# A change to a kernel

A Trainium2 kernel in raw Bass. Each change is traced through the code before it is run; then its result is given, and at the end why.

## The inputs

From the reference program:

~~~python
kernel_name = 'mk_flamingo_gated_d2_seqx_r4_d0dbe0'
~~~

The reference program's inputs, by name, type and shape:

~~~text
x: float32 [4, 512, 512]
ctx_512: float32 [4, 512, 128]
g_xattn: float32 [2]
g_ffn: float32 [2]
L0_ffn_w_gate: float32 [512, 8]
L0_ffn_w_gate_up: float32 [8, 512, 512]
L0_ffn_w_down: float32 [8, 256, 512]
L0_ffn_w_sh_gate_up: float32 [512, 2048]
L0_ffn_w_sh_down: float32 [1024, 512]
L1_ffn_gate_w: float32 [512, 32]
L1_ffn_wg: float32 [32, 512, 192]
L1_ffn_wu: float32 [32, 512, 192]
L1_ffn_wd: float32 [32, 192, 512]
L1_ffn_sg: float32 [512, 384]
L1_ffn_su: float32 [512, 384]
L1_ffn_sd: float32 [384, 512]
~~~

## The kernel

This version passes the check below. Parts that the changes do not touch are left out, as marked.

~~~python
from contextlib import ExitStack
import concourse.bass as bass
from concourse import mybir
ALU = mybir.AluOpType
ACT = mybir.ActivationFunctionType
AX = mybir.AxisListType
F32 = mybir.dt.float32
F32R = mybir.dt.float32r
I32 = mybir.dt.int32
P = 128
B, S, H = 4, 512, 512
TOK = B * S
TT = TOK // P
TPB = S // P
QH, KVH = 32, 8
D = H // QH
G = QH // KVH
KVD = KVH * D
EPS = 1e-5
UNITS = B * KVH
RING = 8
LAG_MAX, LAG_NEG, LAG_EXP, LAG_OUT = 1, 2, 3, 4
SLOTS = TPB * G
PAIR = 2 * D
# ... lines 25 to 32 stand in the diff
        order += [("max", 2 * d), ("max", 2 * d + 1)]
        order += [("turn", 0)] * (d == TURN_AT) + [("q", 0)] * (d == TURN_Q_AT and k % 2)
    return [(k, *entry) for entry in order]
RING_ORDER = [entry for k in range(KVH) for entry in ring_order(k)]
RING_BANK = {entry: i % 3 for i, entry in enumerate(RING_ORDER)}
def make_attention(nc, layer, t):
    x = t["x"]
    with ExitStack() as ctx:
        def sb(name, shape, dt=F32):
            return ctx.enter_context(nc.sbuf_tensor(f"{name}_{layer}", shape, dt))
        def sem(name):
            return t["sem"]("attn_" + name)
        score_ps = ctx.enter_context(nc.psum_tensor(f"score_ps_{layer}", [P, 2, 2, S], F32))
        ring_ps = ctx.enter_context(nc.psum_tensor(f"ring_ps_{layer}", [P, 3, S], F32))
        out_ps = ctx.enter_context(nc.psum_tensor(f"out_ps_{layer}", [P, S], F32))
        xh = sb("xh", [P, TPB, 2, KVH, PAIR])
        ctx_tok = sb("ctx_tok", [P, TT, KVD])
        ctx_T = sb("ctx_T", [P, 2, TOK])
        k_hi, k_lo = sb("k_hi", [P, 2, TOK], F32R), sb("k_lo", [P, 2, TOK], F32R)
        v_ones = sb("v_ones", [P, RING, TPB, 32])
        stats, mean_var, rstd, minus_half = t["stats"], t["mean_var"], t["rstd"], t["minus_half"]
        gate_raw = sb("gate_raw", [P, 2])
        gate = t["gates"]
        q_raw = sb("q_raw", [P, 2, S])
        q_hi, q_lo = sb("q_hi", [P, 2, 2, S], F32R), sb("q_lo", [P, 2, 2, S], F32R)
        no_max = sb("no_max", [P // 4, 2, S])
        q_turned = sb("q_turned", [P, RING, 2, S], F32R)
        k_turned = sb("k_turned", [P, RING, S], F32R)
        maxima = sb("maxima", [P, 2, SLOTS])
        max_parts = sb("max_parts", [P, 2, 2 * SLOTS], F32R)
        max_rows = sb("max_rows", [2 * SLOTS, 2, P], F32R)
# ... lines 64 to 70 stand in the diff
        x_first, x_loaded = [sem(f"x_first_{c}") for c in range(TPB)], [sem(f"x_loaded_{b}") for b in range(B)]
        ln_stats, ln_var, ln_rstd, ln_done = sem("ln_stats"), sem("ln_var"), sem("ln_rstd"), sem("ln_done")
        gate_ready, pool_set, filled = sem("gate_ready"), sem("pool_set"), sem("filled")
        k_hi_made, k_lo_made, v_gated, v_ready = sem("k_hi_made"), sem("k_lo_made"), sem("v_gated"), sem("v_ready")
        q_turns, q_copied, q_hi_made, q_split = sem("q_turns"), sem("q_copied"), sem("q_hi_made"), sem("q_split")
        second_q = sem("second_q")
        placed = [sem("placed_even"), sem("placed_odd")]
        max_scored, max_taken = sem("max_scored"), sem("max_taken")
        max_hi, max_split, max_turned, max_copied = sem("max_hi"), sem("max_split"), sem("max_turned"), sem("max_copied")
# ... lines 80 to 85 stand in the diff
                for k in range(KVH):
                    step(b, k)
            for k in range(LAG_OUT):
                step(B, k)
        def stage(b, k, lag):
            if isinstance(b, int) and not 0 <= b * KVH + k - lag < UNITS:
                return None
            return b * KVH + (k - lag)
        def batch_head(b, k, lag):
            return b + (k - lag) // KVH, (k - lag) % KVH
        def past(b, k, n):
            return not isinstance(b, int) or b * KVH + k >= n
        def turn_of(b, k):
            if k % 2 == 0 or b * KVH + k + 3 >= UNITS:
                return None
            return b * (KVH // 2) + (k + 3) // 2
        def max_place(b, k, i):
            lag, n = LAG_MAX - (i + AHEAD) // SLOTS, (i + AHEAD) % SLOTS
            return lag, n, stage(b, k, lag)
        def ring(k, what, i=0):
            return ring_ps[:, RING_BANK[k, what, i], :]
        block = ctx.enter_context(nc.Block())
        @block.sync
        def _(sp):
            def load_ctx_T(b):
                sp.dma_start(ctx_T[:, :, b * S:(b + 1) * S], t["ctx_T"][:, :, b * S:(b + 1) * S]).then_inc(ctx_T_loaded[b], 16)
            def load_x(b):
                sp.dma_start(x[:, b * TPB:(b + 1) * TPB, :],
                             t["x_rows"][b * S:(b + 1) * S, :].rearrange("(n p) d -> p n d", p=P)).then_inc(x_loaded[b], 16)
            for c in range(TPB):
                sp.dma_start(x[:, c, :], t["x_rows"][c * P:(c + 1) * P, :]).then_inc(x_first[c], 16)
            load_ctx_T(0)
            sp.dma_start(ctx_tok[:], t["ctx"].rearrange("b (n p) d -> p (b n) d", p=P)).then_inc(ctx_loaded, 16)
            def place(b, k):
                if stage(b, k, 0) is None:
                    return
                sp.wait_ge(k_lo_made, 2 * b + 2)
                sp.nop(nofuse=True)
                if past(b, k, RING):
                    sp.wait_ge(scored, b * (2 * TPB * KVH) + 2 * TPB * (k - RING + 1))
                    sp.nop(nofuse=True)
                if past(b, k, 2):
                    sp.wait_ge(placed[k % 2], b * (16 * PLACES * KVH // 2) + 16 * PLACES * (k // 2))
                    sp.nop(nofuse=True)
                half, rows = k // 4, slice((k % 4) * PAIR, (k % 4 + 1) * PAIR)
                for part, src in ((0, k_hi), (1, k_lo), (2, k_hi)):
                    sp.dma_start(k_turned[part:P:4, k, :].bitcast(F32), src[rows, half, bass.ds(b * S, S)].bitcast(F32)
# ... lines 133 to 135 left out
                sp.nop(nofuse=True)
                if (b, k) == (0, 0):
                    sp.wait_ge(second_q, 2)
                sp.nop(nofuse=True)
                for part, src in ((0, q_hi), (1, q_hi), (2, q_lo)):
                    sp.dma_start(q_turned[part:P:4, k, :, :].bitcast(F32), src[rows, half, :, :].bitcast(F32)
                                 ).then_inc(placed[k % 2], 16)
            def place_max(b, k):
                if (u := stage(b, k, LAG_NEG)) is None:
                    return
                par, slot = (k - LAG_NEG) % 2, (k - LAG_NEG) % RING
                sp.wait_ge(max_copied, u + 1)
                for part in range(2):
                    sp.dma_start(q_turned[3 + 4 * part:P:64, slot, :, :].bitcast(F32),
                                 max_rows[part * SLOTS:(part + 1) * SLOTS, par, :].bitcast(F32)).then_inc(max_placed[par], 16)
# ... lines 151 to 159 left out
        def _(pool):
# ... lines 161 to 165 left out
            pool.memset(v_ones[:, :, :, D:D + 1], 1.0).then_inc(pool_set, 1)
            pool.memset(pick[:], 0.0).then_inc(picked, 1)
            pool.wait_ge(picked, 1)
            pool.affine_select(out=pick[:], in_=pick[:], compare_op=ALU.not_equal, fill=1.0, base=0,
                               pattern=[[-P // G, G], [-1, USED]], channel_multiplier=1).then_inc(picked, 1)
# ... lines 171 to 173 left out
                pool.wait_ge(ln_var, n + b + 1)
                pool.tensor_tensor(out=rstd[:, tiles], in0=mean_var[:, tiles, 1], in1=minus_half[:, tiles], op=ALU.pow
                                   ).then_inc(ln_rstd, 1)
            def put_v(b, k):
                if (u := stage(b, k, LAG_MAX)) is None:
                    return
                bb, g = batch_head(b, k, LAG_MAX)
                if past(b, k, LAG_MAX + RING):
                    pool.wait_ge(pv_done, TPB * u + (TPB - TPB * RING))
                    pool.nop(nofuse=True)
                pool.tensor_copy(v_ones[:, (k - LAG_MAX) % RING, :, 0:D], ctx_tok[:, bass.ds(bb * TPB, TPB), g * D:(g + 1) * D]
                                 ).then_inc(v_ready, 1)
            def split_max(b, k):
                if (u := stage(b, k, LAG_NEG)) is None:
                    return
                par = (k - LAG_NEG) % 2
                pool.wait_ge(max_taken, SLOTS * u + SLOTS)
                if past(b, k, LAG_NEG + 2):
                    pool.wait_ge(max_turned, u + (-1))
                pool.nop(nofuse=True)
                pool.tensor_copy(max_parts[:, par, 0:SLOTS], maxima[:, par, :]).then_inc(max_hi, 1)
                pool.wait_ge(max_hi, u + 1)
                pool.nop(nofuse=True)
                pool.tensor_tensor(out=max_parts[:, par, SLOTS:2 * SLOTS], in0=maxima[:, par, :],
                                   in1=max_parts[:, par, 0:SLOTS].bitcast(F32), op=ALU.subtract).then_inc(max_split, 1)
            def split_q(b, k):
                if (turn := turn_of(b, k)) is None:
                    return
                pair, half = (k + 3) // 2 % 2, (k + 3) // 4 % 2
                pool.wait_ge(q_copied, turn + 1)
                if past(b, k, 5):
                    for par in range(2):
                        pool.wait_ge(placed[par], b * (16 * PLACES * KVH // 2) + 32 * PLACES * ((k + 3) // 4 - 1))
                        pool.nop(nofuse=True)
                pool.nop(nofuse=True)
                pool.tensor_copy(q_hi[:, half, pair, :], q_raw[:, pair, :]).then_inc(q_hi_made, 1)
                pool.wait_ge(q_hi_made, max(1, turn))
                pool.nop(nofuse=True)
                pool.tensor_tensor(out=q_lo[:, half, pair, :], in0=q_raw[:, pair, :], in1=q_hi[:, half, pair, :].bitcast(F32),
                                   op=ALU.subtract).then_inc(q_split, 1)
            def add_x(b, k):
                if (u := stage(b, k, LAG_OUT)) is None:
# ... lines 216 to 222 stand in the diff
            root(0)
            split_q(-1, 5)
            pool.wait_ge(ctx_loaded, 16)
            pool.wait_ge(gate_ready, 1)
            pool.tensor_scalar(ctx_tok[:], ctx_tok[:], gate[:, 0:1], None, ALU.mult).then_inc(v_gated, 1)
            def step(b, k):
                if k == 3 and b < B - 1:
                    root(b + 1)
                split_max(b, k)
                if isinstance(b, int) and b == 0 and k == LAG_MAX:
                    pool.wait_ge(v_gated, 1)
                put_v(b, k)
                split_q(b, k)
                add_x(b, k)
                if isinstance(b, int) and b == B and k >= 1:
                    root(k - 1, B)
            steps(step)
        @block.tensor
        def _(pe):
            ident, ident_r = t["ident"], t["ident_r"]
            def ring_bank_free(b, k, what, i=0):
                at = RING_ORDER.index((k, what, i))
                for back in range(1, len(RING_ORDER)):
                    k0, what, i = RING_ORDER[at - back]
                    if RING_BANK[k0, what, i] != RING_BANK[RING_ORDER[at]]:
                        continue
                    b0, k0 = (b, k0) if back <= at else (b, k0 - KVH)
                    if isinstance(b0, int) and b0 * KVH + k0 < -KVH:
                        return
                    if what == "max":
                        _, n, u = max_place(b0, k0, i)
                        if u is not None:
                            return pe.wait_ge(max_taken, SLOTS * u + n + 1)
                    elif what == "turn":
                        if (u := stage(b0, k0, LAG_OUT)) is not None:
                            pe.wait_ge(out_read, u + 1)
                        if (u := stage(b0, k0, LAG_NEG)) is not None:
                            pe.wait_ge(max_copied, u + 1)
                        if u is not None or stage(b0, k0, LAG_OUT) is not None:
                            return
                    elif -3 <= b0 * KVH + k0 < UNITS - 3:
                        return pe.wait_ge(q_copied, b0 * (KVH // 2) + (k0 + 3) // 2 + 1)
            def turn_q(b, k):
                if (turn := turn_of(b, k)) is None:
# ... lines 267 to 270 left out
                for c in range(TPB):
                    mm = pe.transpose(ring(k, "q")[:, c * P:(c + 1) * P],
                                      xh[:, c, pair, first:first + 4, :].rearrange("p u e -> p (u e)"), ident[:])
                mm.then_inc(q_turns, 1)
            def turn_max(b, k):
                if (u := stage(b, k, LAG_NEG)) is None:
                    return
                pe.wait_ge(max_split, u + 1)
                ring_bank_free(b, k, "turn")
                pe.transpose(ring(k, "turn")[0:2 * SLOTS, SLOTS * USED:SLOTS * USED + P].bitcast(F32R),
                             max_parts[:, (k - LAG_NEG) % 2, :], ident_r[:]).then_inc(max_turned, 1)
            def turn_out(b, k):
                if (u := stage(b, k, LAG_OUT)) is None:
                    return
                pe.wait_ge(out_copied, u + 1)
                if stage(b, k, LAG_NEG) is None:
                    ring_bank_free(b, k, "turn")
                if isinstance(b, int) and u == 0:
                    pe.wait_ge(picked, 2)
                for c in range(TPB):
                    mm = pe.matmul(ring(k, "turn")[:, c * G * USED:(c + 1) * G * USED], out_rows[:, c * P:(c + 1) * P],
                                   pick[:].rearrange("p h e -> p (h e)"), start=True, stop=True)
                mm.then_inc(out_turned, 1)
            def head_rows(a):
                return slice(64 * a, 64 * a + 64)
            def score_for_max(b, k, i):
                lag, n, u = max_place(b, k, i)
                if u is None:
                    return
                slot, par = (k - lag) % RING, (k - lag) % 2
                c, h = n // G, n % G
                if n == 0:
                    pe.wait_ge(placed[par], 16 * PLACES * ((u + 2 - par) // 2) if isinstance(u, int) else
                               b * (16 * PLACES * KVH // 2) + 16 * PLACES * ((k - lag) // 2 + 1))
                ring_bank_free(b, k, "max", i)
                rows = head_rows(h % 2)
                pe.matmul(ring(k, "max", i), q_turned[rows, slot, h // 2, c * P:(c + 1) * P],
                          k_turned[rows, slot, :], start=True, stop=True).then_inc(max_scored, 1)
            def score_for_exp(b, k, c, pair, a):
                lag, c = (LAG_EXP, c) if c < TPB else (LAG_EXP - 1, 0)
                if (u := stage(b, k, lag)) is None:
                    return
                slot, par = (k - lag) % RING, (k - lag) % 2
                n = 2 * c + pair
                if n == 0 and a == 1:
                    pe.wait_ge(max_placed[par], 16 * u + (32 if par == 0 else 16))
                if a == 1 and (past(b, k, lag + 1) or n >= 2):
                    pe.wait_ge(exped, 2 * TPB * u + (n - 1))
                rows = head_rows(a)
                mm = pe.matmul(score_ps[:, pair, a, :], k_turned[rows, slot, c * P:(c + 1) * P],
                               q_turned[rows, slot, pair, :], start=True, stop=True)
                if a == 0:
                    mm.then_inc(scored, 1)
            def probs_times_v(b, k, c):
                if (u := stage(b, k, LAG_EXP)) is None:
                    return
                if c == 0:
                    pe.wait_ge(v_ready, u + 1)
                    if past(b, k, LAG_EXP + 1):
                        pe.wait_ge(out_copied, u + 0)
                pe.wait_ge(exped, 2 * TPB * u + 2 * c + 2)
                for h in range(G):
                    mm = pe.matmul(out_ps[32 * h:32 * h + 32, :], v_ones[:, (k - LAG_EXP) % RING, c, :],
                                   probs[:, c % 2, h // 2, h % 2, :], start=(c == 0), stop=(c == TPB - 1))
                mm.then_inc(pv_done, 1)
            turn_q(-1, 5)
            turn_q(-1, 7)
            def step(b, k):
                for d in range(SLOTS // 2):
                    c, pair = d // 2, d % 2
                    score_for_max(b, k, 2 * d)
                    score_for_exp(b, k, c + 1, pair, 1)
                    score_for_exp(b, k, c + 1, pair, 0)
                    score_for_max(b, k, 2 * d + 1)
                    if pair == 1:
                        probs_times_v(b, k, c)
                    if d == TURN_AT:
                        turn_max(b, k)
                        turn_out(b, k)
                    if d == TURN_Q_AT:
                        turn_q(b, k)
            steps(step)
        @block.scalar
        def _(act):
            for i, g in enumerate((t["g_xattn"], t["g_ffn"])):
                act.dma_start(gate_raw[:, i:i + 1], g[layer:layer + 1].rearrange("(a n) -> a n", a=1).to_broadcast([P, 1])
                              ).then_inc(gate_loaded, 16)
            act.wait_ge(gate_loaded, 32)
            act.activation(gate[:], gate_raw[:], ACT.Tanh).then_inc(gate_ready, 1)
            def round_k(b):
                act.wait_ge(ctx_T_loaded[b], 16)
                act.activation(k_hi[:, :, b * S:(b + 1) * S], ctx_T[:, :, b * S:(b + 1) * S], ACT.Copy).then_inc(k_hi_made, 1)
            def copy_q(b, k):
                if (turn := turn_of(b, k)) is None:
                    return
                act.wait_ge(q_turns, turn + 1)
                if turn == 3:
                    act.wait_ge(second_q, 2)
# ... lines 369 to 374 stand in the diff
                act.wait_ge(scored, 2 * TPB * u + 2 * c + pair + 1)
                if past(b, k, LAG_EXP + 1) or c >= 2:
                    act.wait_ge(pv_done, TPB * u + (c - 1))
                act.activation(probs[:, c % 2, pair, :, :], score_ps[:, pair, :, :], ACT.Exp,
                               scale=float(D) ** -0.5).then_inc(exped, 1)
            def copy_out(b, k):
                if (u := stage(b, k, LAG_OUT)) is None:
                    return
                act.wait_ge(pv_done, TPB * u + TPB)
                if past(b, k, LAG_OUT + 1):
                    act.wait_ge(out_turned, u + 0)
                act.activation(out_rows[:], out_ps[:], ACT.Copy).then_inc(out_copied, 1)
            def step(b, k):
                if b == 0 and k in (2, 4, 6):
                    round_k(k // 2)
                for n in range(2 * TPB):
# ... lines 391 to 396 stand in the diff
            copy_q(-1, 5)
            copy_q(-1, 7)
            steps(step)
        @block.vector
        def _(dve):
            def moments_of_tile(b, c):
                i = b * TPB + c
                dve.bn_stats(stats[:, i, :], x[:, i, :]).then_inc(ln_stats, 1)
            def moments_of_batch(b, n=0):
                dve.wait_ge(ln_stats, 2 * TPB * (n + b) + TPB)
                for i in range(b * TPB, (b + 1) * TPB):
                    dve.bn_aggr(mean_var[:, i, :], stats[:, i, :]).then_inc(ln_stats, 1)
                dve.wait_ge(ln_stats, 2 * TPB * (n + b) + 2 * TPB)
                var = mean_var[:, b * TPB:(b + 1) * TPB, 1]
                dve.tensor_scalar(var, var, EPS, None, ALU.add).then_inc(ln_var, 1)
            def normalize(b, c):
                tile = slice(b * TPB + c, b * TPB + c + 1) if isinstance(b, int) else bass.ds(b * TPB + c, 1)
                dve.tensor_scalar(xh[:, c, :, :, :].rearrange("p a u e -> p u a e"),
                                  x[:, tile, :].rearrange("p t (u a e) -> p (t u) a e", u=KVH, a=2),
                                  mean_var[:, tile, 0:1].rearrange("p a o -> p (a o)"), rstd[:, tile],
                                  ALU.subtract, ALU.mult).then_inc(ln_done, 1)
            def next_batch(b, k, n):
                c, rest = divmod(n, 4)
                if b + 1 >= B or rest:
                    return
                if k == 2:
                    if c == 0:
                        dve.wait_ge(x_loaded[b + 1], 16)
                    moments_of_tile(b + 1, c)
                elif k == 3 and c == 0:
                    moments_of_batch(b + 1)
                elif k == 3 and c < TPB - 1:
                    split_k(b + 1, c - 1)
                elif k == KVH // 2:
                    if c == 0:
                        dve.wait_ge(ln_rstd, b + 2)
                        dve.wait_ge(q_turns, b * (KVH // 2) + KVH // 2)
                    normalize(b + 1, c)
            def split_k(b, half):
                dve.wait_ge(k_hi_made, b + 1)
                cols = slice(b * S, (b + 1) * S)
                dve.tensor_tensor(k_lo[:, half, cols], ctx_T[:, half, cols], k_hi[:, half, cols].bitcast(F32), ALU.subtract
                                  ).then_inc(k_lo_made, 1)
            def split_second_q():
                dve.wait_ge(q_copied, 2)
                dve.tensor_copy(q_hi[:, 0, 1, :], q_raw[:, 1, :]).then_inc(second_q, 1)
                dve.wait_ge(second_q, 1)
                dve.tensor_tensor(q_lo[:, 0, 1, :], q_raw[:, 1, :], q_hi[:, 0, 1, :].bitcast(F32), ALU.subtract).then_inc(second_q, 1)
            for c in range(TPB):
                dve.wait_ge(x_first[c], 16)
                moments_of_tile(0, c)
            moments_of_batch(0)
            dve.wait_ge(ln_rstd, 1)
            for c in range(TPB):
                normalize(0, c)
            for half in range(2):
                split_k(0, half)
            split_second_q()
            def take_max(b, k, i):
                lag, n, u = max_place(b, k, i)
                if u is None:
                    return
                par, c, h = (k - lag) % 2, n // G, n % G
                if n == 0 and past(b, k, lag + 2):
                    dve.wait_ge(max_split, u + (-1))
# ... lines 462 to 489 stand in the diff
                    for c in range(TPB):
                        moments_of_tile(k - 1, c)
# ... lines 492 to 500 stand in the diff
SCHED = P + 8
PRODUCTS = ((0, 0), (0, 1), (1, 0))
SOFT_SEMS = ("gathered_a", "gathered_b", "accumulated_a", "accumulated_b")
def make_ffn(nc, layer, t):
    x, gate = t["x"], t["gates"][:, 1:2]
    E, F, FS, K = t["E"], t["F"], t["FS"], t["K"]
    HC = H // P
    FC = FS // P
    FK = 2
    FW = F // FK
    NBK = 2
    ROWS = TOK + P
    PAIRS = TT * K
    HOTS = min(4, 2 * HC * F // 512)
    EVERY, DOWN = (4 * HC, 0) if layer == 0 else (3, TPB * FC)
    GU = 6 * HC * FC // EVERY
    TABLE_BANK = 4
    def hots_by(g, done, down=0):
        return (g - 1) * (GU + DOWN) + done // EVERY + down
    with ExitStack() as ctx:
        def sb(name, shape, dt=F32):
            return ctx.enter_context(nc.sbuf_tensor(f"{name}_f{layer}", shape, dt))
        def sem(name):
            return t["sem"]("ffn_" + name)
        def soft_sem(name):
            return t["soft_sems"][layer][name]
        def dram(name, shape, dt=F32):
            return nc.dram_tensor(f"{name}_f{layer}", shape, dt, kind="Internal").ap()
        bank = ctx.enter_context(nc.psum_tensor(f"bank_f{layer}", [P, 8, 512], F32))
        xh_rows = dram("xh_rows", (ROWS, H))
        acc_rows = t["out"] if layer == 1 else dram("acc_rows", (ROWS, H))
        sched_dram = dram("sched_dram", (P, 3), I32)
        stats, mean_var, rstd, minus_half = t["stats"], t["mean_var"], t["rstd"], t["minus_half"]
        with ExitStack() as first_use:
            xh = first_use.enter_context(nc.sbuf_tensor(f"xh_f{layer}", [P, 2, TPB, H], F32))
        x_parts = sb("x_parts", [P, 2, HC, S], F32R)
        w_router = sb("w_router", [P, HC, E])
        logits_T = sb("logits_T", [E, S])
        logits = sb("logits", [P, TT, E])
        with ExitStack() as first_use:
            first_use.enter_context(nc.sbuf_tensor(f"w_gu_even_f{layer}", [P, HC, 2 * F], F32))
            slot_hot = first_use.enter_context(nc.sbuf_tensor(f"slot_hot_f{layer}", [P, HOTS, P], F32R))
# ... lines 543 to 562 left out
        ones_e, before, before_n = sb("ones_e", [P, E]), sb("before", [P, E]), sb("before_n", [P, E])
# ... lines 564 to 584 left out
        ln_stats, ln_var, ln_rstd, ln_done = sem("ln_stats"), sem("ln_var"), sem("ln_rstd"), sem("ln_done")
        weights_in, spare_stored, const_set = (sem(n) for n in ("weights_in", "spare_stored", "const_set"))
        router_in = sem("router_in")
        xh_stored = [sem("xh_stored_even"), sem("xh_stored_odd")]
        xt_turned, xt_copied, lT_done, lT_copied, l_turned, logits_in = (sem(n) for n in
            ("xt_turned", "xt_copied", "lT_done", "lT_copied", "l_turned", "logits_in"))
        shifted, activated, chain = sem("shifted"), sem("activated"), sem("chain")
        mask_ready, ranked, ranks_read, y0_added = sem("mask_ready"), sem("ranked"), sem("ranks_read"), sem("y0_added")
        sched_ready, sched_out, sched_in = sem("sched_ready"), sem("sched_out"), sem("sched_in")
        places_ready, slot_hot_made, tile_hot_made, hot_used = (sem(n) for n in
            ("places_ready", "slot_hot_made", "tile_hot_made", "hot_used"))
        table_ready = sem("table_ready")
        gu_done, silu_done, h_done, y_done, y_read = (sem(n) for n in ("gu_done", "silu_done", "h_done", "y_done", "y_read"))
        acc_set, expert_w = sem("acc_set"), sem("expert_w")
        in_cols, gathered, xg_turned, xg_copied = sem("in_cols"), [soft_sem("gathered_a"), soft_sem("gathered_b")], sem("xg_turned"), sem("xg_copied")
        egu_done, esilu_done, eh_done, eh_turned, eh_copied, ey_done, ey_copied = (sem(n) for n in
            ("egu_done", "esilu_done", "eh_done", "eh_turned", "eh_copied", "ey_done", "ey_copied"))
        gu_hi_done, gu_split, dn_hi_done, dn_split, xg_hi, eh_hi = (sem(n) for n in
            ("gu_hi_done", "gu_split", "dn_hi_done", "dn_split", "xg_hi", "eh_hi"))
        sx_hi, sx_split, sw_hi, sw_split = sem("sx_hi"), sem("sx_split"), sem("sw_hi"), sem("sw_split")
        gate_done = sem("gate_done")
        out_cols = sem("out_cols")
# ... lines 607 to 612 left out
        def _(sp):
# ... lines 614 to 625 left out
            def load_expert(e, half):
                for piece in range(2):
                    if not isinstance(e, int):
                        sp.wait_ge(gu_split, 2 * e + (piece - 3))
                        sp.nop(nofuse=True)
                    rows, n = slice(piece * HC // 2, (piece + 1) * HC // 2), HC * F
                    sp.dma_start(w_gu[:, half, rows, :].rearrange("p c f -> p (c f)"),
                                 t["w_gu"](e)[:, :, piece * n:(piece + 1) * n].rearrange("a p n -> p (a n)")).then_inc(expert_w, 16)
                    sp.wait_ge(expert_w, 48 * e + (16 * piece + 16))
                    sp.nop(nofuse=True)
                if not isinstance(e, int):
                    sp.wait_ge(dn_split, e - 1)
                    sp.nop(nofuse=True)
# ... lines 639 to 656 left out
            with sp.Fori(1, E // 2) as pair:
                for half in range(2):
                    e = pair * 2 + half
                    sp.wait_ge(expert_w, 48 * e)
                    sp.nop(nofuse=True)
# ... lines 662 to 664 left out
            sp.nop(nofuse=True)
            sp.wait_ge(accumulated[1], turns * 16)
            sp.nop(nofuse=True)
        @block.gpsimd
        def _(pool):
# ... lines 670 to 698 left out
            for f in range(FC):
                pool.wait_ge(silu_done, f + 1)
                pool.tensor_tensor(out=h_T[:, f, :], in0=silu_T[:, f % NBK, :], in1=h_T[:, f, :], op=ALU.mult
# ... lines 702 to 722 left out
            def gather(i, half):
                pool.wait_ge(in_cols, i + 1)
                pool.nop(nofuse=True)
# ... lines 726 to 731 left out
            def scatter(i, half, others):
                pool.wait_ge(out_cols, i + 1)
                pool.wait_ge(ey_copied, i + 1)
                if others is not None:
                    pool.wait_ge(accumulated[1 - half], others)
                    pool.nop(nofuse=True)
                pool.indirect_dma_start(acc_rows, bass.IndirectOffsetOnAxis(ap=idx_out[:, half:half + 1], axis=0),
                                        y_tok[:, half, :], None, compute_op=ALU.add).then_inc(accumulated[half], 16)
            def step(i, half, others=None):
                if others is None:
# ... lines 742 to 756 left out
            with pool.Fori(2, turns) as turn:
                step(turn * 2 + 1, 1)
                step(turn * 2 + 2, 0)
# ... lines 760 to 765 left out
        def _(pe):
# ... lines 767 to 785 left out
            def turn_logits(b):
# ... lines 787 to 789 left out
                pe.nop(nofuse=True)
# ... lines 791 to 874 left out
            def gate_up(i, half, e):
# ... lines 876 to 879 left out
                n, par = 0, pe.snap(e % 2)
                for d in range(HC):
                    for x_part, w_part in PRODUCTS:
                        mm = pe.matmul(bank[:, half, 0:2 * F], xg_T[:, half, x_part, d, :],
                                       w_gu_parts[:, bass.ds(par, 1), w_part, d, :].rearrange("p a f -> p (a f)"),
# ... lines 885 to 894 left out
            def down(i, half, e, before=None):
                pe.wait_ge(eh_copied, i + 1)
                if before is not None:
# ... lines 898 to 901 left out
                n, par = 0, pe.snap(e % 2)
                for f in range(FK):
                    for h_part, w_part in PRODUCTS:
                        mm = pe.matmul(bank[:, 2 + half, :], hg_T[:, half, h_part, f, :],
                                       w_dn_parts[:, bass.ds(par, 1), w_part, f, :].rearrange("p a f -> p (a f)"),
# ... lines 907 to 945 left out
        def _(act):
            def copy_batch(b):
                for c in range(TPB):
                    act.wait_ge(xt_turned, TPB * b + c + 1)
                    act.activation(xT[:, :, bass.ds(b * S + c * P, P)], bank[:, c % 2, :].rearrange("p (d m) -> p d m", d=HC),
                                   ACT.Copy).then_inc(xt_copied, 1)
            def copy_logits_T(b):
# ... lines 953 to 955 left out
                act.activation(logits_T[:], bank[0:E, 2, :], ACT.Copy).then_inc(lT_copied, 1)
            def copy_logits(b):
                act.wait_ge(l_turned, b + 1)
                act.activation(logits[:, b * TPB:(b + 1) * TPB, :].rearrange("p t e -> p (t e)"),
                               bank[:, 3, 0:TPB * E], ACT.Copy).then_inc(logits_in, 1)
# ... lines 961 to 976 left out
            def shared_x_hi(g):
                act.wait_ge(gu_done, g * FC)
                act.activation(x_parts[:, 0, :, :], xT[:, :, g * S:(g + 1) * S], ACT.Copy).then_inc(sx_hi, 1)
            def shared_w_hi(n):
                f = n % FC
                for o, w in ((0, w_sh_gate), (1, w_sh_up)):
                    act.wait_ge(gate_done if o == 0 else gu_done, n)
                    act.activation(w_sh_parts[:, o, 0, :, :], w[:, :, f * P:(f + 1) * P], ACT.Copy).then_inc(sw_hi, 1)
            def shared_silu(g, f):
# ... lines 986 to 989 left out
                if g == 0:
                    act.activation(h_T[:, f, :], bank[:, 2 * (n % NBK) + 1, :], ACT.Copy)
# ... lines 992 to 998 left out
            for c in range(TPB):
                act.wait_ge(y_done, c + 1)
                act.activation(y0(c), bank[:, 6 + c % 2, :], ACT.Copy, scale=gate[:, 0:1]).then_inc(y_read, 1)
# ... lines 1002 to 1011 left out
            def gu_hi(e, piece):
                act.wait_ge(expert_w, 48 * e + (16 * piece + 16))
                par = e % 2 if isinstance(e, int) else act.snap(e % 2)
                rows = slice(piece * HC // 2, (piece + 1) * HC // 2)
                act.activation(w_gu_parts[:, bass.ds(par, 1), 0, rows, :].rearrange("p a d f -> p (a d f)"),
                               w_gu[:, bass.ds(par, 1), rows, :].rearrange("p a d f -> p (a d f)"), ACT.Copy
                               ).then_inc(gu_hi_done, 1)
            def dn_hi(e):
                act.wait_ge(expert_w, 48 * e + 48)
                par = e % 2 if isinstance(e, int) else act.snap(e % 2)
                act.activation(w_dn_parts[:, bass.ds(par, 1), 0, :, :].rearrange("p a f h -> p (a f h)"),
                               w_dn[:, bass.ds(par, 1), :, :].rearrange("p a f h -> p (a f h)"), ACT.Copy).then_inc(dn_hi_done, 1)
            def x_hi(i, half):
# ... lines 1025 to 1027 left out
                act.activation(xg_T[:, half, 0, :, :].rearrange("p d m -> p (d m)"), bank[:, 6, :], ACT.Copy).then_inc(xg_hi, 1)
            def h_hi(i, half, before=None):
                act.wait_ge(eh_turned, i + 1)
                if before is not None:
# ... lines 1032 to 1034 left out
                act.activation(hg_T[:, half, 0, :, :].rearrange("p f m -> p (f m)"), bank[0:FW, 7, 0:FK * P], ACT.Copy
# ... lines 1036 to 1041 left out
            def y_out(i, half, before=None):
                act.wait_ge(ey_done, i + 1)
                if before is not None:
# ... lines 1045 to 1048 left out
                act.activation(idx_out[:, half:half + 1], row, ACT.Copy).then_inc(out_cols, 1)
                act.activation(y_tok[:, half, :], bank[:, 2 + half, :], ACT.Copy, scale=weight).then_inc(ey_copied, 1)
# ... lines 1051 to 1086 left out
            with act.Fori(1, turns) as turn:
                step(turn * 2 + 1, 1)
                step(turn * 2 + 2, 0)
# ... lines 1090 to 1094 left out
        def _(dve):
            def normalize(i):
# ... lines 1097 to 1101 left out
                dve.tensor_scalar(xh[:, (i // TPB) % 2, i % TPB, :], x[:, i, :], mean_var[:, i, 0:1], rstd[:, i:i + 1],
                                  ALU.subtract, ALU.mult).then_inc(ln_done, 1)
# ... lines 1104 to 1116 left out
            def then(ins, signal=None, value=None):
                if signal is not None:
# ... lines 1119 to 1124 left out
            def over_e(a):
                return a[:, :, None].to_broadcast([P, TT, E])
            dve.wait_ge(const_set, CONSTS)
            if layer == 0:
# ... lines 1129 to 1133 left out
                then(dve.reciprocal(stat2[:], stat1[:]))
                then(dve.tensor_tensor(prob[:], prob[:], over_e(stat2), ALU.mult))
# ... lines 1136 to 1140 left out
            kth = top[:, :, K - 1:K].to_broadcast([P, TT, E])
# ... lines 1142 to 1144 left out
            then(dve.tensor_scalar(stat1[:], stat1[:], -1.0, float(K), ALU.mult, ALU.add))
            flat = "p t e -> p (t e)"
            then(dve.tensor_tensor_scan(tmp[:].rearrange(flat), reset_e[:].rearrange(flat), tied[:].rearrange(flat), 0.0,
                                        ALU.mult, ALU.add))
            then(dve.tensor_tensor(tmp[:], tmp[:], over_e(stat1), ALU.is_le))
            then(dve.tensor_tensor(tied[:], tied[:], tmp[:], ALU.mult))
# ... lines 1151 to 1154 left out
            then(dve.reciprocal(stat2[:], stat1[:]))
            then(dve.tensor_scalar(stat2[:], stat2[:], gate[:, 0:1], None, ALU.mult))
            then(dve.tensor_tensor(weight[:], prob[:], over_e(stat2), ALU.mult))
# ... lines 1158 to 1160 left out
            then(dve.tensor_tensor_scan(cum_t[:].rearrange(flat_t), reset_t[:].rearrange(flat_t), total_t[:].rearrange(flat_t),
                                        0.0, ALU.mult, ALU.add))
# ... lines 1163 to 1168 left out
            then(dve.tensor_tensor_scan(ends_f[:], ones_e[:], tiles_f[:], 0.0, ALU.mult, ALU.add))
            then(dve.tensor_tensor(expert_base[:], ends_f[:], tiles_f[:], ALU.subtract))
            then(dve.tensor_scalar(expert_base[:], expert_base[:], float(P), 1.0, ALU.mult, ALU.add))
            then(dve.tensor_tensor(row1[:], above[:], expert_base[:, None, :].to_broadcast([P, TT, E]), ALU.add))
            then(dve.tensor_tensor(row1[:], row1[:], mask[:], ALU.mult))
# ... lines 1174 to 1181 left out
            then(dve.tensor_copy(entry[:, :, :, 0], token_f[:, :, None].to_broadcast([P, TT, K])))
            def weights_of(k):
                then(dve.tensor_tensor(tmp[:], row1[:], top_rows[:, :, k:k + 1].to_broadcast([P, TT, E]), ALU.is_equal))
                then(dve.tensor_tensor(tmp[:], tmp[:], weight[:], ALU.mult))
# ... lines 1186 to 1188 left out
            def over_t(a):
                return a[:, :, None].to_broadcast([P, E, TT])
            first_to, last_from = before, before_n
            def experts_ended():
                then(dve.tensor_copy(ends_i[:], ends_f[:]))
                then(dve.tensor_scalar(before[:], ends_f[:], tile_f[:, 0:1], None, ALU.is_le))
                then(dve.tensor_tensor(before_n[:], before[:], tiles_f[:], ALU.mult))
                then(dve.tensor_reduce(ncol[:, 0:1], before[:], AX.X, ALU.add))
                then(dve.tensor_reduce(ncol[:, 1:2], before_n[:], AX.X, ALU.add))
            def next_expert():
                then(dve.tensor_scalar(next_e[:], ncol[:, 0:1], 1.0, None, ALU.add))
                then(dve.tensor_scalar(has_next[:], next_e[:], float(E), None, ALU.is_lt))
                then(dve.tensor_tensor(next_e[:], next_e[:], has_next[:], ALU.mult))
                then(dve.tensor_tensor(has_next[:], ncol[:, 1:2], tile_f[:], ALU.is_equal))
            def schedule_of():
                then(dve.tensor_tensor(sched_f[:, 1:2], next_e[:], has_next[:], ALU.mult))
                then(dve.tensor_scalar(sched_f[:, 0:1], ncol[:, 0:1], float(E - 1), None, ALU.min))
                then(dve.tensor_scalar(turns_i[:, 0:1], ends_i[:, E - 1:E], 1, None, ALU.logical_shift_right))
                then(dve.tensor_scalar(turns_i[:, 1:2], turns_i[:, 0:1], 2.0, -1.0, ALU.mult, ALU.add))
                then(dve.tensor_scalar(turns_i[:, 2:3], turns_i[:, 0:1], 2.0, -2.0, ALU.mult, ALU.add))
            def turn_counts():
# ... lines 1210 to 1212 left out
                then(dve.tensor_scalar(turns_i[:, 5:6], turns_i[:, 0:1], 2.0, -4.0, ALU.mult, ALU.add))
            def last_tokens():
                then(dve.tensor_scalar(first_to[:], cum_t[:, :, TT - 1], float(P), None, ALU.min))
                then(dve.tensor_scalar(last_from[:], tiles_f[:], float(P), float(-P), ALU.mult, ALU.add))
                then(dve.tensor_tensor(total_t[:], cum_t[:], over_t(last_from), ALU.is_le))
                then(dve.tensor_reduce(last_from[:], total_t[:], AX.X, ALU.add))
            def first_tokens():
                then(dve.tensor_tensor(total_t[:], cum_t[:], over_t(first_to), ALU.is_lt))
                then(dve.tensor_scalar(meets[:], first_to[:], float(P), float(TT), ALU.is_lt, ALU.mult))
                then(dve.tensor_reduce(first_to[:], total_t[:], AX.X, ALU.add))
                then(dve.tensor_tensor(first_to[:], first_to[:], meets[:], ALU.add))
            def experts_meet():
                then(dve.tensor_tensor(meets[:, 0:E - 1], first_to[:, 1:E], last_from[:, 0:E - 1], ALU.is_ge))
                then(dve.tensor_copy(meets[:, E - 1:E], ones_e[:, 0:1]))
                then(dve.scalar_tensor_tensor(meets[:], ends_f[:], tile_f[:, 0:1], meets[:], ALU.is_equal, ALU.mult))
                then(dve.tensor_reduce(has_next[:], meets[:], AX.X, ALU.add))
            def landing_counts():
# ... lines 1230 to 1232 left out
                then(dve.tensor_scalar(sched_i[:, 2:3], next_e[:], 16.0, 16.0, ALU.mult, ALU.max))
                dve.tensor_copy(sched_i[:, 0:2], sched_f[:]).then_inc(sched_ready, 1)
            def tile_one_hot(n):
# ... lines 1236 to 1238 left out
                dve.scalar_tensor_tensor(tile_hot[:, n % HOTS, :, :], count_f[:, None, :].to_broadcast([P, 3, P]),
                                         tile_of[:, i, k:k + 1],
                                         entry[:, i, k, :, None].bitcast(F32).to_broadcast([P, 3, P]),
                                         ALU.is_equal, ALU.mult).then_inc(tile_hot_made, 1)
# ... lines 1243 to 1259 left out
            def gu_lo(e, piece):
                dve.wait_ge(gu_hi_done, 2 * e + (piece + 1))
                par = e % 2 if isinstance(e, int) else dve.snap(e % 2)
                rows = slice(piece * HC // 2, (piece + 1) * HC // 2)
                parts = w_gu_parts[:, bass.ds(par, 1), :, rows, :].rearrange("p a s d f -> p (a s) (d f)")
                dve.tensor_tensor(parts[:, 1, :], w_gu[:, bass.ds(par, 1), rows, :].rearrange("p a d f -> p (a d f)"),
                                  parts[:, 0, :].bitcast(F32), ALU.subtract).then_inc(gu_split, 1)
            def finish_table():
                dve.wait_ge(hot_used, PAIRS)
                part = tmp[:].rearrange("p t e -> p (t e)")[:, 0:P]
                then(dve.scalar_tensor_tensor(part, bank[:, TABLE_BANK, 0:P], 0.5, spare_f[:].to_broadcast([P, P]),
                                              ALU.is_lt, ALU.mult))
# ... lines 1272 to 1285 left out
            for n in range(FC, B * FC):
# ... lines 1287 to 1295 left out
                dve.tensor_tensor(h_T[:, f, :], silu_T[:, n % NBK, :], bank[:, 2 * (n % NBK) + 1, :], ALU.mult
# ... lines 1297 to 1308 left out
                for c in range(TPB):
# ... lines 1310 to 1317 left out
                    dve.scalar_tensor_tensor(xc, bank[:, 6 + c % 2, :], gate[:, 0:1], xc, ALU.mult, ALU.add).then_inc(y_read, 1)
# ... lines 1319 to 1338 left out
            def dn_lo(e):
                dve.wait_ge(dn_hi_done, e + 1)
                par = e % 2 if isinstance(e, int) else dve.snap(e % 2)
                parts = w_dn_parts[:, bass.ds(par, 1), :, :, :].rearrange("p a s f h -> p (a s) (f h)")
                dve.tensor_tensor(parts[:, 1, :], w_dn[:, bass.ds(par, 1), :, :].rearrange("p a f h -> p (a f h)"),
# ... lines 1344 to 1357 left out
            def times_up(i, half):
# ... lines 1359 to 1361 left out
                dve.tensor_tensor(h_tok[:, half, :], silu_g[:, half, :], bank[:, half, F:2 * F], ALU.mult).then_inc(eh_done, 1)
# ... lines 1363 to 1396 left out
            with dve.Fori(1, turns) as turn:
                step(turn * 2 + 1, 1)
                step(turn * 2 + 2, 0)
# ... lines 1400 to 1404 left out
def build_program(nc, arg, out):
    with ExitStack() as ctx:
# ... lines 1407 to 1418 left out
        def sem(name):
            if name not in sems:
                sems[name] = ctx.enter_context(nc.semaphore(name))
            return sems[name]
# ... lines 1423 to 1433 left out
        shared = {"sem": sem, "soft_sems": soft_sems, "x": x, "ident": ident, "ident_r": ident_r, "gates": gates,
# ... lines 1435 to 1453 left out
def kernel(**inputs):
# ... lines 1455 to 1459 left out
    turned = np.asarray(inputs["ctx_512"]).transpose(2, 0, 1).reshape(2, KVH // 2, 1, D, TOK)
    laid_out = {name: inputs[name] for name in INPUTS}
    laid_out["ctx_T"] = np.broadcast_to(turned, (2, KVH // 2, 2, D, TOK)).reshape(2, P, TOK).transpose(1, 0, 2)
    def by_partition(w, rows):
        e, n, f = w.shape
        return w.reshape(e, n // rows, rows, f).transpose(0, 2, 1, 3)
# ... lines 1466 to 1479 left out
~~~

## The check

Each version is built for the chip and then run in the instruction-level simulator with its race detector on. The run must end, and the outputs must be finite and agree with the reference within bounds. A version can fail by a data race, a semaphore race, a deadlock, NaN or inf, wrong values, a read of memory that it has not written, or a refusal by the build. The simulator fills memory that was never written with NaN and refuses most reads of bytes that still belong to an earlier tile. The race detector takes semaphore waits and drains, with what follows from them, as order. Queue order serves between TensorE's matmuls and transposes, except in the row-tile case below; on another engine it does not order a compute instruction's write after an earlier compute instruction's read, whatever the distance. It also counts as data races, when nothing orders them, two engines on one PSUM bank and 32-partition quadrant, reads included; two matmuls from different row tiles of one tiling mode into one bank and quadrant; and two Pool instructions in which different Q7 cores both read or both write the same 16 partitions, the cores being counted from each operand's start partition. A wait on an engine's compute instruction covers its earlier compute instructions. Most reads of SBUF or PSUM bytes last written under another tensor's name are refused, padding included.

## Change 1, to the kernel above

~~~diff
--- before.py
+++ after.py
@@ -25,8 +25,8 @@
 PLACES = 7
 AHEAD = 4
 USED = D + 1
-TURN_AT, TURN_Q_AT, SCALE_AT = 2, 5, 6
-COPY_OUT_AT, COPY_Q_AT = 1, 6
+TURN_AT, TURN_Q_AT, INVERT_AT = 2, 5, 8
+COPY_OUT_AT, COPY_TURN_AT, COPY_Q_AT = 1, 3, 6
 def ring_order(k):
     order = []
     for d in range(SLOTS // 2):
@@ -64,7 +64,7 @@
         pick = sb("pick", [P, G, USED])
         probs = sb("probs", [P, 2, 2, 2, S])
         out_rows = sb("out_rows", [P, S])
-        recip = sb("recip", [P, SLOTS])
+        recip, turned_out = sb("recip", [P, SLOTS]), sb("turned_out", [P, SLOTS * USED])
         scaled = sb("scaled", [P, SLOTS, D])
         ctx_loaded, gate_loaded = sem("ctx_loaded"), sem("gate_loaded")
         ctx_T_loaded = [sem(f"ctx_T_loaded_{b}") for b in range(B)]
@@ -80,6 +80,7 @@
         max_placed = [sem("max_placed_even"), sem("max_placed_odd")]
         scored, exped, pv_done = sem("scored"), sem("exped"), sem("pv_done")
         out_copied, out_turned, picked = sem("out_copied"), sem("out_turned"), sem("picked")
+        out_scaled = sem("out_scaled")
         recip_ready, out_read, x_added = sem("recip_ready"), sem("out_read"), sem("x_added")
         def steps(step):
             for b in range(B):
@@ -216,7 +217,14 @@
                     return
                 bb, g = batch_head(b, k, LAG_OUT)
                 xu = x[:, bass.ds(bb * TPB, TPB), g * (G * D):(g + 1) * (G * D)]
-                pool.wait_ge(out_read, u + 1)
+                rows = turned_out[:].rearrange("p (n e) -> p n e", n=SLOTS)
+                pool.wait_ge(recip_ready, u + 1)
+                if u >= 1:
+                    pool.wait_ge(x_added, u)
+                pool.nop(nofuse=True)
+                pool.tensor_tensor(out=scaled[:], in0=rows[:, :, 0:D], in1=recip[:, :, None].to_broadcast([P, SLOTS, D]),
+                                   op=ALU.mult).then_inc(out_scaled, 1)
+                pool.wait_ge(out_scaled, u + 1)
                 pool.nop(nofuse=True)
                 pool.tensor_tensor(out=xu, in0=xu, in1=scaled[:].rearrange("p (c h) d -> p c (h d)", c=TPB), op=ALU.add
                                    ).then_inc(x_added, 1)
@@ -369,6 +377,22 @@
                 elif turn >= 2:
                     act.wait_ge(q_split, max(1, turn - 2))
                 act.activation(q_raw[:, (k + 3) // 2 % 2, :], ring(k, "q"), ACT.Copy).then_inc(q_copied, 1)
+            def copy_turned(b, k):
+                if (u := stage(b, k, LAG_OUT)) is None:
+                    return
+                act.wait_ge(out_turned, u + 1)
+                if u >= 1:
+                    act.wait_ge(out_scaled, u)
+                act.activation(turned_out[:], ring(k, "turn")[:, 0:SLOTS * USED], ACT.Copy).then_inc(out_read, 1)
+            def copy_max(b, k):
+                if (u := stage(b, k, LAG_NEG)) is None:
+                    return
+                par = (k - LAG_NEG) % 2
+                act.wait_ge(max_turned, u + 1)
+                if past(b, k, LAG_NEG + 2):
+                    act.wait_ge(max_placed[par], 16 * u + (0 if par == 0 else -16))
+                act.activation(max_rows[:, par, :], ring(k, "turn")[0:2 * SLOTS, SLOTS * USED:SLOTS * USED + P], ACT.Copy
+                               ).then_inc(max_copied, 1)
             def exp(b, k, c, pair):
                 if (u := stage(b, k, LAG_EXP)) is None:
                     return
@@ -391,6 +415,9 @@
                     exp(b, k, n // 2, n % 2)
                     if n == COPY_OUT_AT:
                         copy_out(b, k)
+                    if n == COPY_TURN_AT:
+                        copy_turned(b, k)
+                        copy_max(b, k)
                     if n == COPY_Q_AT:
                         copy_q(b, k)
             round_k(0)
@@ -462,28 +489,13 @@
                 dve.wait_ge(max_scored, SLOTS * u + n + 1)
                 col = (2 * (h % 2) + h // 2) * TPB + c
                 dve.tensor_reduce(maxima[:, par, col:col + 1], ring(k, "max", i), AX.X, ALU.max).then_inc(max_taken, 1)
-            def copy_max(b, k):
-                if (u := stage(b, k, LAG_NEG)) is None:
-                    return
-                par = (k - LAG_NEG) % 2
-                dve.wait_ge(max_turned, u + 1)
-                if (out := stage(b, k, LAG_OUT)) is not None:
-                    dve.wait_ge(out_turned, out + 1)
-                if past(b, k, LAG_NEG + 2):
-                    dve.wait_ge(max_placed[par], 16 * u + (0 if par == 0 else -16))
-                dve.tensor_copy(max_rows[:, par, :], ring(k, "turn")[0:2 * SLOTS, SLOTS * USED:SLOTS * USED + P]
-                                ).then_inc(max_copied, 1)
-            def scale_out(b, k):
+            def invert_sums(b, k):
                 if (u := stage(b, k, LAG_OUT)) is None:
                     return
-                turned_out = ring(k, "turn")[:, 0:SLOTS * USED].rearrange("p (n e) -> p n e", n=SLOTS)
-                dve.wait_ge(out_turned, u + 1)
-                dve.reciprocal(recip[:], turned_out[:, :, D]).then_inc(recip_ready, 1)
-                dve.wait_ge(recip_ready, u + 1)
-                if past(b, k, LAG_OUT + 1):
-                    dve.wait_ge(x_added, u + 0)
-                dve.tensor_tensor(scaled[:], turned_out[:, :, 0:D],
-                                  recip[:, :, None].to_broadcast([P, SLOTS, D]), ALU.mult).then_inc(out_read, 1)
+                dve.wait_ge(out_read, u + 1)
+                if u >= 1:
+                    dve.wait_ge(out_scaled, u)
+                dve.reciprocal(recip[:], turned_out[:].rearrange("p (n e) -> p n e", n=SLOTS)[:, :, D]).then_inc(recip_ready, 1)
             def step(b, k):
                 if b == B and k >= 1:
                     dve.wait_ge(x_added, KVH * k)
@@ -492,9 +504,6 @@
                     moments_of_batch(k - 1, B)
                 for n in range(SLOTS):
                     take_max(b, k, n)
-                    if n == SCALE_AT:
-                        copy_max(b, k)
-                        scale_out(b, k)
                     next_batch(b, k, n)
             steps(step)
             dve.wait_ge(x_added, UNITS)
~~~

### Trace

1. The hunks, in order.
 - Constants: `SCALE_AT` goes; `INVERT_AT = 8` and `COPY_TURN_AT = 3` arrive.
 - Buffers: `turned_out`, `[P, SLOTS * USED]` F32 in SBUF, arrives beside `recip`.
 - Semaphores: `out_scaled` arrives.
 - Pool `add_x`: the wait on `out_read` becomes waits on `recip_ready` and `x_added`; a multiply into `scaled` that raises `out_scaled` is added, then a wait on it.
 - ScalarE: `copy_turned` (ring bank to `turned_out`, raises `out_read`) and `copy_max` (ring bank to `max_rows`, raises `max_copied`) are defined.
 - ScalarE step: both are called at `n == COPY_TURN_AT`.
 - VectorE: `copy_max` and `scale_out` are removed; `invert_sums` is defined.
 - VectorE step: the `SCALE_AT` block of three lines is removed.

2. Shapes. `SLOTS` = 4 * 4 = 16 and `USED` = 17, so `turned_out` holds 272 floats, 1088 bytes per partition. The growth is small and the total cannot be formed. The turn bank holds 272 columns of turned output and then 128 columns of turned maxima, 400 of 512 fp32, inside one 2 KiB bank.

3. Loop variables. `steps` runs `for b in range(B)` and `for k in range(KVH)`, then `step(B, k)` for k from 0 to 3. All are Python integers, so `if u >= 1` is decided while the code is written out. `stage(0, 4, LAG_OUT)` gives u = 0; `stage(0, 5, LAG_OUT)` gives u = 1; the last is `stage(4, 3, 4)` = 31.

4. ScalarE `copy_max`. Does dropping the old `dve.wait_ge(out_turned, out + 1)` leave a read of the turn bank beside TensorE's `turn_out` matmuls? In one step `copy_turned` is called first and executes `act.wait_ge(out_turned, u + 1)` on the same queue, before `copy_max`. At k = 2 and 3 `stage(.., LAG_OUT)` is None, and TensorE's `turn_out` also returns, so only the transpose writes the bank. At k = 4, `out_turned` 1 comes from the fourth matmul, issued after the transpose. The PSUM hazard between these engines closes on that wait.

5. Reuse of the turn bank. `ring_bank_free` waits on `out_read >= u + 1` for the output unit and `max_copied >= u + 1` for the unit two back. Both are now raised by the ScalarE reads themselves, so the next TensorE write, three ring entries later, follows both reads. No VectorE read of the turn columns remains.

6. `max_rows`. The writer moves to ScalarE, keeping `max_placed[par]` from the third unit on. For u = 2, par 0, the wait is 32, two DMAs of 16 for unit 0; for u = 3, par 1, it is 48 - 16 = 32. `place_max` still waits on `max_copied >= u + 1`. The buffer is ordered on both sides.

7. Does ScalarE at n = 3 wait on something that itself needs ScalarE later? `out_turned` comes at d = 2. Up to there TensorE needs `exped` at most 8u + 3 for the LAG_EXP unit, which exp n = 2 supplies, and `out_copied`, which `copy_out` at n = 1 supplies. `max_split` comes from Pool's `split_max`, which precedes `add_x` in Pool's step. That placement alone makes no cycle.

8. Pool `add_x` at step (0, 4), u = 0. The first wait is `pool.wait_ge(recip_ready, u + 1)`, so `recip_ready >= 1`. Which instruction raises it? In the new code the increment is on `dve.reciprocal(recip[:], ...)`, inside `invert_sums`. The old one, in `scale_out`, is removed.

9. Who calls `invert_sums`? The VectorE step after the change reads: the end-of-run moments block, then `for n in range(SLOTS):` with `take_max(b, k, n)` and `next_batch(b, k, n)`. The hunk header `-492,9 +504,6` matches three lines removed and none added. `next_batch` is printed in full and calls only moments, `split_k` and `normalize`. `take_max` ends at its `tensor_reduce`.

10. Could another place hold the call? The code before the VectorE step is printed from `def _(dve)` on, apart from the lines the diff itself shows. The hunk offsets agree: +27 before the VectorE hunk and, with its 28 lines becoming 13, +12 after it, which is 492 to 504. No line is inserted between. `INVERT_AT` is named only in its definition among the printed lines. `invert_sums` is local to the VectorE function, so the left-out parts of the Pool, sync and FFN code cannot name it. It is therefore defined and never executed.

11. The consequence, with values. `recip_ready` stays 0. Pool stops at step (0, 4) in `add_x`, at `recip_ready >= 1`, so `scaled` is never written, `out_scaled` stays 0 and `x_added` stays 0. ScalarE passes `copy_turned` at (0, 4) with u = 0, raising `out_read` to 1; at (0, 5), u = 1, it meets `act.wait_ge(out_scaled, 1)` and stops. `copy_max` behind it does not run, so `max_copied` stays at 3.

12. The spread. TensorE's first score at d = 4 of step (0, 5) wants the turn bank and waits on `out_read >= 2`, and stops. VectorE then waits for `max_scored`. Even apart from these, VectorE's closing `dve.wait_ge(x_added, UNITS)` asks for 32 from 0. No increment anywhere can release Pool.

13. Is another failure met earlier? `recip` is never written, but its reader, the Pool multiply, stands behind the wait that never passes, so no unwritten byte is read. `turned_out` is written once, at u = 0, with no reader that runs. Operands are legal by place: the Pool multiply takes `turned_out`, `recip` and `scaled`, all SBUF, which respects the rule of the Trainium skill's PSUM page that GpSimd cannot touch PSUM; the ScalarE copies read PSUM and write SBUF. Steps 4 to 6 left no unordered access in steps (0, 2) to (0, 4).

14. Weighing. The missing call is certain on every schedule and stops Pool at the first output unit; no race or refused operand was found ahead of it. The forecast is a hang: Pool waiting on `recip_ready`, with ScalarE, TensorE and VectorE stopping behind it.

Verdict before the run: it deadlocks (chance of passing: 2 in 100).

### Result

The version deadlocked.

~~~text
DeadlockException: Deadlock detected!
simulate(): machine quiescent with 11 timeline(s) still parked — deadlock:
  The program has branches, so an instruction said to be still to come may never run.
  Core 0: PL is stuck at I-743 (EventSemaphore, just before kernel.py:225): attn_recip_ready (Sem156) is 0 and must be >= 1. Nothing found on this core adds to it.
  Core 0: PE is stuck at I-1681 (EventSemaphore, just before kernel.py:288): attn_max_split (Sem144) is 3 and must be >= 4. PL I-754 (TensorTensor, kernel.py:198) would add 1, but comes 7 instructions after I-743, where PL is stuck; 60 more instructions would add to it.
  Core 0: SP is stuck at I-181 (DMACopy, kernel.py:150): attn_max_copied (Sem146) is 3 and must be >= 4. ACT I-4412 (Activation, kernel.py:394) would add 1, but comes 3 instructions after I-4408, where ACT is stuck; 60 more instructions would add to it.
  Core 0: ACT is stuck at I-4408 (EventSemaphore, just before kernel.py:386): attn_out_turned (Sem153) is 1 and must be >= 2. PE I-1687
~~~

## Trying a fix

Steps 8 to 10 found it. The Pool line of the message, `attn_recip_ready` at 0 where 1 is needed, with nothing found that adds to it, is the uncalled `invert_sums`. The repair supplies its call in the VectorE loop, at the otherwise unused `INVERT_AT`.

~~~diff
--- before.py
+++ after.py
@@ -505,4 +505,6 @@
                 for n in range(SLOTS):
                     take_max(b, k, n)
+                    if n == INVERT_AT:
+                        invert_sums(b, k)
                     next_batch(b, k, n)
             steps(step)
~~~

`recip_ready` now rises once per output unit. At n = 8 VectorE waits on `out_read`, which ScalarE raises at n = 3 after TensorE's d = 2, and that needs no later maximum. The wait on `out_scaled` concerns the preceding unit, so no cycle appears. `turned_out`, `recip` and `scaled` are guarded for reuse by `out_scaled` and `x_added`. The remaining risk is a fault in ScalarE's moved copies that the hang hid; it looks small. Chance of passing: 92 in 100.

The patched version passed the check.

The run confirms that the missing call was the whole fault as far as the check can tell, and that the moved ScalarE copies and the added Pool multiply hold in the simulator; the patched version was not run on a chip. The patch cures the fault: `recip` is now computed for each output unit before Pool reads it. It gives up no part of the change, and the printed lines show no second place to mend.

## Why change 1 failed

The deciding rule comes from the code and the message: a wait on a count that no instruction raises never ends. A chip would hang as well (not run); the Trainium skill's page on debugging hangs lists unsatisfiable semaphore waits as a cause. Before the change, the call of `scale_out` at `n == SCALE_AT` emitted the increment, and the same function waited on it.

The trace in hindsight. Steps 8 to 10 decided it.

Step 11 is false in "it meets `act.wait_ge(out_scaled, 1)` and stops": ScalarE stops one wait earlier, at `out_turned`, which is 1 and must be 2.

Step 12 is false in "TensorE's first score at d = 4 of step (0, 5)": TensorE stops at d = 2, in `turn_max`, with `max_split` 3 against 4. The trace overlooked that Pool, held in step (0, 4), never reaches `split_max` of step (0, 5).

The count "`max_copied` stays at 3" agrees with the message.

To carry over. When a change replaces a function that raises a semaphore, check that code that raises it is still executed, on whichever engine and as often as the waits need, and not only defined, before tracing the waits that depend on it.
